# A change to a kernel

A Trainium2 kernel in raw Bass. Each change is traced through the code before it is run; then its result is given, and at the end why.

## The inputs

From the reference program:

~~~python
kernel_name = 'mk_gnn_preln_d2_gnn_r8_b52c8a'
~~~

The reference program's inputs, by name, type and shape:

~~~text
x: float32 [6250, 128]
src: int32 [106250]
dst: int32 [106250]
edge_attr_128: float32 [106250, 128]
edge_weight: float32 [106250]
L0_gnn_W_msg: float32 [384, 128]
L0_gnn_W_self: float32 [128, 128]
L1_gnn_W1_l: float32 [128, 128]
L1_gnn_b1_l: float32 [128]
L1_gnn_W1_r: float32 [128, 128]
L1_gnn_W2_l: float32 [128, 128]
L1_gnn_b2_l: float32 [128]
L1_gnn_W2_r: float32 [128, 128]
~~~

## The kernel

This version passes the check below. Parts that the changes do not touch are left out, as marked.

~~~python
from contextlib import ExitStack
import numpy as np
import concourse.bass as bass
from concourse import mybir
from concourse.alu_op_type import AluOpType as ALU
F32 = mybir.dt.float32
I32 = mybir.dt.int32
F32R = mybir.dt.float32r
BF16 = mybir.dt.bfloat16
U8 = mybir.dt.uint8
ACT = mybir.ActivationFunctionType
AX = mybir.AxisListType
N = 6250
E = 106250
D = 128
NB = 49
# ... lines 17 to 22 left out
NWC = 13
NCAND = 18
NG = 70
EPS = 1e-5
ND = 3
NPR = 8
NCOV = 6
NU = 3
NK = 4
NDG = 2
NVS = 2
# ... lines 34 to 42 stand in the diff
SUB = 8
SPE = 4
LEAD = 1
GAPS = (5, 5, 6, 4, 4, 6)
MFIRST = 1
EVERY = 3
SPACE = 3
WM = 1.5
MEND = 30
# ... lines 52 to 68 left out
NJ = 3
NR = 2
# ... lines 71 to 91 left out
CI, CIO, CI32, CP, CP32, CDUM, CTHR, CT0, CLB, CUB, CC1, CC2 = np.cumsum(
    [0, 128, 128, 32, 1, 1, 1, NWC, NWC, 1, 1, NWC]).tolist()
NCON = CC2 + NWC
KA, KB, KF, KL, KG, KH, KC = np.cumsum([0, 832, 831, 3, 3, 1, 1]).tolist()
NIDX = 2 * NT + NV + NG
NCHK = KC + NWC * NCAND
def constants():
# ... lines 99 to 112 left out
    for k in range(NWC):
# ... lines 114 to 120 left out
def layout(x, src, dst, ea, ew, wm, ws, w1l, b1, w1r, w2l, b2, w2r):
    pad = EP - E
    srcp = np.concatenate([src, np.zeros(pad, np.int32)])
    dstp = np.concatenate([dst, np.full(pad, PADN, np.int32)])
# ... lines 125 to 139 left out
    for k in range(NWC):
# ... lines 141 to 148 left out
    idx[:, 2 * NT + NV:2 * NT + NV + NG] = b3p.reshape(NG, 4).T[p // 32]
    return {
        "x": np.concatenate([x, np.zeros((NP - N, D), np.float32)]),
        "ea": np.concatenate([ea, np.zeros((pad, D), np.float32)]),
# ... lines 153 to 159 left out
        "wts": np.concatenate([ws, wm[0:D], wm[D:2 * D], wm[2 * D:], w1l.T, w1r.T, w2l.T, w2r.T], 1),
        "bia": np.ascontiguousarray(np.broadcast_to(np.concatenate([b1, b2])[None], (128, 2 * D))),
    }
def build(nc, A, out):
    ctx = ExitStack()
    def sb(name, shape, dt, where=ctx):
        return where.enter_context(nc.sbuf_tensor(name, shape, dt))
    def sem(name):
        return ctx.enter_context(nc.semaphore(name))
    def dram(name, shape, dt):
        return nc.dram_tensor(name, shape, dt, kind="Internal").ap()
    h_d = dram("h_d", (NP, D), F32)
    x1_d = dram("x1_d", (NP, D), F32)
    c_d = dram("c_d", (NB, 128, NB, 128), U8)
    cnt_d = dram("cnt_d", (NWC * 512, 1), F32)
# ... lines 175 to 177 left out
    g1_d = dram("g1_d", (NP, D), F32)
    g2_d = dram("g2_d", (NP, D), F32)
    r1_d = dram("r1_d", (NP, D), F32)
    r2_d = dram("r2_d", (NP, D), F32)
    with ctx:
        ps = [ctx.enter_context(nc.psum_tensor(f"ps{i}", [128, 512], F32)) for i in range(4)]
        pc = ctx.enter_context(nc.psum_tensor("pc", [128, 4, 512], F32))
# ... lines 185 to 187 left out
        W = sb("W", [128, 8, D], F32)
        bia = sb("bia", [128, 2, D], F32)
# ... lines 190 to 199 left out
        iota = con[:, CIO:CIO + 128]
        cnt = sb("cnt", [128, NWC], F32)
        c1f = sb("c1f", [128, NWC], F32)
        c1i = sb("c1i", [128, NWC], I32)
        wv = sb("wv", [128, 64], F32)
        vt = sb("vt", [128, 1], F32)
        pos = sb("pos", [128, 2, NWC], I32)
        invc = sb("invc", [128, NB], F32)
        drel = sb("drel", [128, NT], F32)
        OH = sb("OH", [128, 2, NCOV, 128], F32)
# ... lines 210 to 212 left out
        rowid = sb("rowid", [128, NG], F32)
        def scope(*shapes):
            with ExitStack() as part:
                return [sb(n, shape, dt, part) for n, shape, dt in shapes]
        hi, = scope(("hi", [128, NB, D], F32R))
        H = sb("H", [128, NB, D], F32)
        rows, rcm, win, wdl, wky = scope(
            ("rows", [128, NWC, 128], I32), ("rcm", [128, NWC, 128], F32), ("win", [128, NWC, 256], I32),
# ... lines 221 to 230 stand in the diff
        Kt, Dg, Sg, Pg, gT, aT, ut, xe, x2, rl, vs, mxs, sms, lns = scope(
            ("Kt", [128, NK, 4, 512], F32R), ("Dg", [128, NDG, 12, D], F32), ("Sg", [128, NDG, 12, 32], F32),
            ("Pg", [128, NPR, D], F32), ("gT", [128, 2, D], F32), ("aT", [128, 2, 512], F32),
            ("ut", [128, 2, D], F32), ("xe", [128, 2, D], F32), ("x2", [128, 4, 4, D], F32), ("rl", [128, 4, 4, D], F32),
            ("vs", [128, NVS, VB, D], F32), ("mxs", [128, NB], F32), ("sms", [128, NB], F32), ("lns", [128, NB], F32))
        slo = ExitStack()
        sdt = sb("sdt", [128, 2], I32, slo)
        swt = sb("swt", [128, 1], F32, slo)
        sdf = sb("sdf", [128, 1], F32, slo)
        sR = sb("sR", [128, 258], F32, slo)
        sdg = sb("sdg", [128, 128], F32, slo)
        sel = sb("sel", [128, 128], F32, slo)
        stp = sb("stp", [128, 128], F32, slo)
        sfm = sb("sfm", [128, 4], F32, slo)
        sid = sb("sid", [128, 1], I32, slo)
        sO = sb("sO", [128, 258], F32, slo)
        sT = sb("sT", [128, 384], F32, slo)
        sh = sb("sh", [128, 128], F32, slo)
        sx = sb("sx", [128, 128], F32, slo)
        sy = sb("sy", [128, 128], F32, slo)
        sst = sb("sst", [128, 6], F32, slo)
        smv = sb("smv", [128, 2], F32, slo)
        sv = sb("sv", [128, 8], F32, slo)
        slo.close()
        Dt = sb("Dt", [128, ND, 12, 257], F32)
        Sw = sb("Sw", [128, ND, 12, 32], F32)
        Pt = sb("Pt", [128, NPR, 257], F32)
        AB = sb("AB", [128, 2, 257], F32)
        Tb = sb("Tb", [128, 2, 384], F32)
# ... lines 260 to 275 stand in the diff
        s_lw = sem("s_lw")
        s_xc = [sem(f"s_xc{i}") for i in range(7)]
        s_c1 = sem("s_c1")
        s_rf = sem("s_rf")
        s_pos = sem("s_pos")
        s_wf = sem("s_wf")
        s_v = sem("s_v")
        s_vp = sem("s_vp")
# ... lines 284 to 293 left out
        def link(e, ins):
            chain[0] += 1
            ins.then_inc(s_dc, 1)
            e.wait_ge(s_dc, chain[0])
# ... lines 298 to 301 left out
        rec2 = A["rec"].rearrange("(e two) o -> e (two o)", two=2)
        def common_sp(e):
# ... lines 304 to 310 left out
            e.dma_start(W[:, :, :], A["wts"].rearrange("p (k f) -> p k f", f=D)).then_inc(s_lw, 16)
            e.dma_start(bia[:, :, :], A["bia"].rearrange("p (k f) -> p k f", f=D)).then_inc(s_lw, 16)
# ... lines 313 to 315 left out
        def common_dve(e):
# ... lines 317 to 319 left out
            thr = con[:, CTHR:CTHR + NWC]
            cand = chk[:, KC:KC + NWC * NCAND].rearrange("p (k c) -> p k c", c=NCAND)
            link(e, e.tensor_tensor(cnd[:, :, :], cand, thr.unsqueeze(2).broadcast_to([128, NWC, NCAND]), ALU.is_lt))
            link(e, e.tensor_reduce(cnt[:, :], cnd[:, :, :], AX.X, ALU.add))
            link(e, e.scalar_tensor_tensor(c1f[:, :], cnt[:, :], -1.0, con[:, CT0:CT0 + NWC], ALU.add, ALU.add))
            link(e, e.tensor_scalar(c1f[:, :], c1f[:, :], 0.0, None, ALU.max))
            e.tensor_copy(c1i[:, :], c1f[:, :]).then_inc(s_c1, 1)
            e.tensor_tensor(wv[:, 0:13], cnt[:, :], con[:, CC1:CC1 + NWC], ALU.is_lt)
            e.tensor_tensor(wv[:, 13:26], cnt[:, :], con[:, CC2:CC2 + NWC], ALU.is_gt)
            e.scalar_tensor_tensor(wv[:, 26:29], chk[:, KL:KL + 3], -31.0, chk[:, KF:KF + 3], ALU.add, ALU.is_gt)
            e.tensor_tensor(wv[:, 29:30], chk[:, KG:KG + 1], con[:, CLB:CLB + 1], ALU.is_lt)
            e.tensor_tensor(wv[:, 30:31], chk[:, KH:KH + 1], con[:, CUB:CUB + 1], ALU.is_gt)
            link(e, e.tensor_tensor(ck1[:, 0:831], chk[:, KA:KA + 831], chk[:, KA + 1:KA + 832], ALU.is_gt))
            e.tensor_reduce(wv[:, 31:32], ck1[:, 0:831], AX.X, ALU.add)
            e.tensor_scalar(ck2[:, 0:831], chk[:, KA:KA + 831], 2, None, ALU.arith_shift_right)
            link(e, e.tensor_scalar(ck3[:, 0:831], chk[:, KB:KB + 831], 2, None, ALU.arith_shift_right))
            link(e, e.tensor_tensor(ck1[:, 0:831], ck2[:, 0:831], ck3[:, 0:831], ALU.is_equal))
            link(e, e.tensor_reduce(wv[:, 32:33], ck1[:, 0:831], AX.X, ALU.add))
            e.tensor_reduce(vt[:, :], wv[:, 0:33], AX.X, ALU.add).then_inc(s_v, 1)
            def stats(c):
                i = c % 2
                e.wait_ge(s_xc[c], 16)
                for b in range(7):
                    last = e.bn_stats(st[:, i, b, :], H[:, 7 * c + b, :])
                link(e, last)
                for b in range(7):
                    last = e.bn_aggr(mv[:, i, b, :], st[:, i, b, :])
                link(e, last)
                e.tensor_scalar(ve[:, i, :], mv[:, i, :, 1], EPS, None, ALU.add).then_inc(s_ve, 1)
            def scale(c):
                i = c % 2
                e.wait_ge(s_sq, c + 1)
                link(e, e.reciprocal(rs[:, i, :], sd[:, i, :]))
                link(e, e.tensor_tensor(tm[:, i, :], rs[:, i, :], rs[:, i, :], ALU.mult))
                link(e, e.tensor_tensor(tm[:, i, :], tm[:, i, :], ve[:, i, :], ALU.mult))
                link(e, e.tensor_scalar(tm[:, i, :], tm[:, i, :], -0.5, 1.5, ALU.mult, ALU.add))
                if c >= 2:
                    e.wait_ge(s_ln, c - 1)
                link(e, e.tensor_tensor(rs[:, i, :], rs[:, i, :], tm[:, i, :], ALU.mult))
                e.scalar_tensor_tensor(nm[:, i, :], mv[:, i, :, 0], -1.0, rs[:, i, :], ALU.mult, ALU.mult)\
                    .then_inc(s_rs, 1)
            stats(0)
            for c in range(7):
# ... lines 363 to 368 left out
                if c == 3:
                    e.wait_ge(s_rf, 16 * NWC)
                    link(e, e.tensor_tensor(rcm[:, :, :], rows[:, :, :],
                                            thr.unsqueeze(2).broadcast_to([128, NWC, 128]), ALU.is_lt))
                    link(e, e.tensor_reduce(cnt[:, :], rcm[:, :, :], AX.X, ALU.add))
                    link(e, e.scalar_tensor_tensor(c1f[:, :], c1f[:, :], 128.0, cnt[:, :], ALU.mult, ALU.add))
                    e.tensor_copy(pos[:, 1, :], c1f[:, :])
                    e.tensor_scalar(pos[:, 0, :], c1f[:, :], 2.0, None, ALU.mult).then_inc(s_pos, 1)
        def common_act(e):
# ... lines 378 to 380 left out
            def apply(c):
                e.wait_ge(s_rs, c + 1)
                for b in range(7):
                    last = e.activation(H[:, 7 * c + b, :], H[:, 7 * c + b, :], ACT.Relu,
                                        bias=nm[:, c % 2, b:b + 1], scale=rs[:, c % 2, b:b + 1])
                last.then_inc(s_ln, 1)
# ... lines 387 to 394 left out
        def common_pool(e):
# ... lines 396 to 403 left out
            for k in range(NKW):
                e.indirect_dma_start(wwin[:, k, :], None, A["eww"],
                                     bass.IndirectOffsetOnAxis(pos[:, 1, KW + k:KW + k + 1], 0)).then_inc(s_wf, 16)
# ... lines 407 to 413 left out
        def turns():
# ... lines 415 to 500 left out
            last = sage(s2_d, g2_d, 6) + [
# ... lines 502 to 511 left out
            return [
# ... lines 513 to 520 left out
                loop(NB - 1, *last, store(out, sy[:, :])),
                once(*[(en, lambda e, b, f=f: f(e, NB - 1)) for en, f in last],
                     ("sp", lambda e, b: e.dma_start(out[128 * (NB - 1):N, :], sy[0:rest, :]))),
            ]
        def general(me):
            def run(e):
                if me in ("sp", "pool"):
                    e.wait_ge(s_hst, 16 * 7)
                if me == "pool":
                    e.wait_ge(s_wf, 16 * (NWC + NKW))
                if me == "pe":
                    e.wait_ge(s_lw, 32)
                if me == "dve":
                    e.wait_ge(s_wf, 16 * (NWC + NKW))
# ... lines 535 to 537 left out
                def body(g, n, steps, i):
                    for s, (who, f) in enumerate(steps):
                        if who == me:
# ... lines 541 to 544 left out
                            if who == "pool":
                                ins.then_inc(s_pd[g], 16)
                                own = sum(w == "pool" for w, _ in steps)
                                nth = sum(w == "pool" for w, _ in steps[:s + 1])
                                e.wait_ge(s_pd[g], i * (16 * own) + 16 * nth)
# ... lines 550 to 572 left out
        def task(name, **parts):
            for who, part in parts.items():
                for i, f in enumerate(part if isinstance(part, list) else [part]):
# ... lines 576 to 583 left out
        NGP = final[BM - 1] + 1
        GQ0 = first[BM]
        NGQ = NG - GQ0
        thr = con[:, CTHR:CTHR + NWC]
# ... lines 588 to 598 left out
        s_iv, s_tab, s_tt, s_te, s_cn, s_cr, s_jr, s_cm, s_ce, s_sq1, s_q1, s_qe, s_mm = [
            sem(n) for n in ("s_iv", "s_tab", "s_tt", "s_te", "s_cn", "s_cr", "s_jr", "s_cm", "s_ce", "s_sq1", "s_q1",
# ... lines 601 to 614 left out
            n = len(ring)
            for k in range(n):
                mine = [m for m in turns_ if m % n == k]
                if mine:
                    e.wait_ge(ring[k], 16 * (max(mine) // n + 1))
        def slots(e):
            e.wait_ge(s_li, 48)
            base = dix[:, NT:NT + NV]
            e.tensor_tensor(drel[:, :].rearrange("p (v j) -> p v j", j=3),
# ... lines 624 to 632 stand in the diff
        def windows(e):
            T = [128, NWC, 128]
            e.wait_ge(s_wf, 16 * (NWC + NKW))
            w = win[:, :, :].rearrange("p k (s two) -> p k s two", two=2)
            link(e, e.tensor_tensor(wdl[:, :, :], w[:, :, :, 1], thr.unsqueeze(2).broadcast_to(T), ALU.subtract))
            for j in range(4):
                link(e, e.tensor_scalar(wky[:, :, :], wdl[:, :, :], float(j), None, ALU.is_equal))
                link(e, e.tensor_reduce(cnq[:, :, j], wky[:, :, :], AX.X, ALU.add))
            e.sem_inc(s_cn, 1)
            link(e, e.tensor_scalar(wky[:, :, :], wdl[:, :, :], 3.0, 512.0, ALU.is_gt, ALU.mult))
            link(e, e.tensor_tensor(wdl[:, :, :], wdl[:, :, :], wky[:, :, :], ALU.add))
            link(e, e.tensor_scalar(rows[:, :, :], w[:, :, :, 0], 7, 2, ALU.arith_shift_right,
                                    ALU.logical_shift_left))
            link(e, e.tensor_tensor(wdl[:, :, :], wdl[:, :, :], rows[:, :, :], ALU.add))
            link(e, e.tensor_scalar(rows[:, :, :], w[:, :, :, 0], 127, None, ALU.bitwise_and))
            link(e, e.tensor_copy(wky[:, :, :], rows[:, :, :]))
            e.sem_inc(s_tab, 1)
        def cnt_out(e):
            e.wait_ge(s_cn, 1)
            e.dma_start(cnt_d.rearrange("(k p j) o -> p k (j o)", p=128, j=4), cnq[:, :, :]).then_inc(s_cr, 16)
            e.wait_ge(s_cr, 16)
            e.dma_start(cn49[:, :], cnt_d[0:NP, :].rearrange("(b p) o -> b (p o)", p=128)).then_inc(s_cr, 16)
        def flip_tables(i):
            src, dst = ((wdl, keyT), (wky, remT))[i % 2]
            k0 = 4 * (i // 2)
            n = min(4, NWC - k0)
            bank = hand(2, s_te, i + 1)
            def pe(e):
                if i == 0:
                    e.wait_ge(s_tab, 1)
                bank(e)
                for k in range(n):
                    last = e.transpose(ps[2][:, 128 * k:128 * k + 128], src[:, k0 + k, :], ident)
# ... lines 666 to 672 stand in the diff
            def pe(e):
                bank(e)
                for k in range(NKW):
# ... lines 676 to 688 stand in the diff
            def pe(e):
                e.wait_ge(s_cr, 32)
                bank(e)
                e.transpose(ps[2][:, 0:NB], cn49[:, :], ident[0:NB, 0:NB]).then_inc(s_tt, 1)
            def dve(e):
                e.wait_ge(s_tt, 10)
                link(e, e.tensor_scalar(invc[:, :], ps[2][:, 0:NB], 1.0, None, ALU.max))
                e.sem_inc(s_iv, 1)
                link(e, e.reciprocal(invc[:, :], invc[:, :]))
            task("flip_counts", pe=pe, dve=dve)
        def edge_rows(e, dst, s, g, sems):
            for v in range(group_tiles(g) // 3):
                e0 = 1536 * g + 384 * v
                e.dma_start(dst[:, s, 3 * v:3 * v + 3, :],
                            A["ea"][e0:e0 + 384, :].rearrange("(p j) f -> p j f", j=3)).then_inc(sems[s], 16)
        def slot_weights(e, S, s, g):
            n = group_tiles(g)
            T = [128, n, 32]
            link(e, e.tensor_tensor(S[:, s, 0:n, :], con[:, CI32:CI32 + 32].unsqueeze(1).broadcast_to(T),
                                    drel[:, 12 * g:12 * g + n].unsqueeze(2).broadcast_to(T), ALU.is_equal))
            return e.tensor_tensor(S[:, s, 0:n, :], S[:, s, 0:n, :],
                                   ew[:, 12 * g:12 * g + n].unsqueeze(2).broadcast_to(T), ALU.mult)
# ... lines 711 to 731 left out
        def level1(g):
# ... lines 733 to 735 left out
            def pe(e):
# ... lines 737 to 742 left out
                for j in range(3):
                    for i in range(nw):
                        t = 3 * i + j
                        last = e.matmul(ps[0][32 * i:32 * i + 32, 0:257], Sw[:, s, t, :], Dt[:, s, t, :],
                                        start=(j == 0), stop=(j == 2), skip_group_check=True)
                last.then_inc(s_p1, 1)
            def act(e):
                e.wait_ge(s_p1, g + 1)
                gone = [b for b in range(BM) if first[b] <= g - NPR]
# ... lines 752 to 754 left out
                e.activation(Pt[0:32 * nw, g % NPR, :], ps[0][0:32 * nw, 0:257], ACT.Copy).then_inc(s_pe, 1)
            task("level1", pe=pe, act=act)
        def load_q(x):
            s = x % 2
            def sp(e):
                if x >= 2:
                    e.wait_ge(s_q1, x - 1)
                edge_rows(e, Dq[:, :, :, 0:128], s, GQ0 + x, s_eq)
            def dve(e):
                if x >= 2:
                    e.wait_ge(s_q1, x - 1)
                slot_weights(e, Sq, s, GQ0 + x).then_inc(s_sq1, 1)
            task("load_q", sp=sp, dve=dve)
        def level1_q(x):
# ... lines 769 to 772 left out
            def pe(e):
# ... lines 774 to 776 left out
                for j in range(3):
                    for i in range(nw):
                        t = 3 * i + j
                        last = e.matmul(ps[0][32 * i:32 * i + 32, 0:129], Sq[:, s, t, :], Dq[:, s, t, :],
                                        start=(j == 0), stop=(j == 2), skip_group_check=True)
                last.then_inc(s_q1, 1)
            def act(e):
                e.wait_ge(s_q1, x + 1)
                gone = [b for b in range(BM, NB) if first[b] <= g - NPQ]
# ... lines 786 to 788 left out
                e.activation(Pq[0:32 * nw, x % NPQ, :], ps[0][0:32 * nw, 0:129], ACT.Copy).then_inc(s_qe, 1)
            task("level1_q", pe=pe, act=act)
        seq = {}
        def block_sum(b):
# ... lines 793 to 796 left out
            width, off = (257, 0) if b < BM else (129, 128)
            def rows_in(g):
                return 32 * (group_tiles(g) // 3)
            def dve(e):
                if n >= 2:
                    e.wait_ge(s_p2, n - 1)
                for i, g in enumerate(gs):
                    r = rows_in(g)
                    last = e.tensor_scalar(OH[0:r, n % 2, i, :], iota[0:r, :], 128.0 * b, rowid[0:r, g:g + 1],
                                           ALU.add, ALU.is_equal)
                last.then_inc(s_oh, 1)
            def pe(e):
# ... lines 809 to 814 left out
                for i, g in enumerate(gs):
                    r = rows_in(g)
                    rhs = Pt[0:r, g % NPR, :] if b < BM else Pq[0:r, (g - GQ0) % NPQ, :]
                    last = e.matmul(ps[1][:, 0:width], OH[0:r, n % 2, i, :], rhs, start=(i == 0),
                                    stop=(i == len(gs) - 1))
                last.then_inc(s_p2, 1)
            def act(e):
# ... lines 822 to 825 left out
                e.activation(AB[:, n % 2, off:257], ps[1][:, 0:width], ACT.Copy).then_inc(s_ab, 1)
# ... lines 827 to 832 left out
        def block_flip(b):
# ... lines 834 to 838 left out
            def pe(e):
# ... lines 840 to 843 left out
                for o, t in enumerate((AB[:, n % 2, 0:128], AB[:, n % 2, 128:256], H[:, b, :])):
                    if o or b < BM:
                        last = e.transpose(ps[1][:, 128 * o:128 * o + 128], t, ident)
                last.then_inc(s_tr, 1)
            def act(e):
                if n >= 2:
                    e.wait_ge(s_li0, n - 1)
                if b >= BM:
                    e.wait_ge(s_mm, 7 * (b - BM + 1))
                    e.activation(Tb[:, n % 2, 0:128], ps[2][:, 0:128], ACT.Copy)
                    e.wait_ge(s_tr, n + 1)
                    e.activation(Tb[:, n % 2, 128:384], ps[1][:, 128:384], ACT.Copy).then_inc(s_tb, 1)
                else:
                    e.wait_ge(s_tr, n + 1)
                    e.activation(Tb[:, n % 2, :], ps[1][:, 0:384], ACT.Copy).then_inc(s_tb, 1)
            task("block_flip", pe=pe, act=act)
        def block_mix(b):
# ... lines 861 to 863 left out
            def pe(e):
# ... lines 865 to 868 left out
                T = Tb[:, i, :]
                e.matmul(ps[3][:, 0:256], T[:, 256:384], W[:, 0:2, :].rearrange("p k f -> p (k f)"), start=True,
                         stop=False, skip_group_check=True)
                e.matmul(ps[3][:, 0:128], T[:, 0:128], W[:, 2, :], start=False, stop=False, skip_group_check=True)
                e.matmul(ps[3][:, 0:128], T[:, 128:256], W[:, 3, :], start=False, stop=True, skip_group_check=True)\
                    .then_inc(s_li0, 1)
            def product(e):
                e.wait_ge(s_li0, n + 1)
                e.wait_ge(s_xt[n % 3], 16 * (n // 3 + 1))
                e.scalar_tensor_tensor(tt[:, i, :], ps[3][:, 128:256], AB[:, i, 256:257], xt[:, n % 3, :],
                                       ALU.mult, ALU.add).then_inc(s_t1, 1)
            def add(e):
# ... lines 881 to 884 left out
                e.tensor_tensor(x1[:, n % 3, :], tt[:, i, :], ps[3][:, 0:128], ALU.add).then_inc(s_rd, 1)
# ... lines 886 to 891 left out
            def shifted(e):
# ... lines 893 to 895 left out
                e.tensor_scalar(ve[:, i, 0:1], mv[:, i, 0, 1:2], EPS, None, ALU.add).then_inc(s_x1, 1)
# ... lines 897 to 904 left out
            task("block_mix", pe=pe, dve=[product, add, moments, variance, shifted], sp=[sp], act=[act])
        def block_norm(b):
# ... lines 907 to 913 left out
            def newton1(e):
                e.wait_ge(s_t4, n + 1)
                e.scalar_tensor_tensor(tm[:, i, 0:1], rs[:, i, 0:1], ve[:, i, 0:1], rs[:, i, 0:1], ALU.mult,
                                       ALU.mult).then_inc(s_t5, 1)
            def newton2(e):
                e.wait_ge(s_t5, n + 1)
                e.tensor_scalar(tm[:, i, 0:1], tm[:, i, 0:1], -0.5, 1.5, ALU.mult, ALU.add).then_inc(s_t6, 1)
            def newton3(e):
                e.wait_ge(s_t6, n + 1)
                e.tensor_tensor(rs[:, i, 0:1], rs[:, i, 0:1], tm[:, i, 0:1], ALU.mult).then_inc(s_t7, 1)
            def bias(e):
                e.wait_ge(s_t7, n + 1)
                e.scalar_tensor_tensor(nm[:, i, 0:1], mv[:, i, 0, 0:1], -1.0, rs[:, i, 0:1], ALU.mult, ALU.mult)\
# ... lines 927 to 938 left out
        def give(L, b):
# ... lines 940 to 946 left out
            def act(e):
# ... lines 948 to 952 left out
                e.activation(hT[:, m % 2, :], ps[1][:, 384:512], ACT.Copy).then_inc(s_pv, 1)
            task("give", pe=pe, act=act)
        def give_r(L, b):
# ... lines 956 to 962 left out
            def dve(e):
# ... lines 964 to 966 left out
                e.tensor_tensor(rt[:, m % 2, :], ps[3][:, 256:384], bia[:, L, :], ALU.add).then_inc(s_pq, 1)
            def sp(e):
                e.wait_ge(s_pq, m + 1)
                e.dma_start((r1_d, r2_d)[L][128 * b:128 * b + 128, :], rt[:, m % 2, :]).then_inc(s_rr[m % 2], 16)
            task("give_r", pe=pe, dve=dve, sp=sp)
        plain_blocks = list(range(BG))
        order = []
        for i in range(NB - BM):
            take_ = plain_blocks[MEND * i // (NB - BM):MEND * (i + 1) // (NB - BM)]
            order += [BM + i] + take_ if MFIRST else take_ + [BM + i]
        order += plain_blocks[MEND:]
# ... lines 978 to 1010 stand in the diff
            k = octs[i]
            b = k // 4
            mine = b >= BM
            m = k - 4 * BM
            n = count_blocks.index(b) if b < BG else None
            def pe(e):
                e.wait_ge(s_jr, i + 1)
                if t >= 2:
                    e.wait_ge(s_ce, t - 1)
# ... lines 1020 to 1033 stand in the diff
                    e.wait_ge(s_cs[n % 2], 16 * (n // 2))
                e.wait_ge(s_cm, t + 1)
                if mine and b > BM:
                    e.wait_ge(s_mm, 7 * (b - BM))
                o = 32 * (k % 4) + 16 * v
                dst = Mt[:, :, o:o + 16] if mine else Cb[:, n % 2, :, o:o + 16]
                src = pc[:, 2 * (t % 2):2 * (t % 2) + 2, :].rearrange("p x (w c) -> p (x w) c", c=256)[:, :, 0:196]
                e.activation(dst.rearrange("p q (w d) -> p w q d", d=4),
                             src.rearrange("p w (q d) -> p w q d", d=4), ACT.Copy).then_inc(s_ce, 1)
# ... lines 1043 to 1052 left out
        def weigh(b, j):
            bank = hand(2, s_iv, 1) if j == 0 else None
            def pe(e):
                if j == 0:
                    bank(e)
                    e.wait_ge(s_ce, 2 * (octs.index(4 * b + 3) + 1))
                    if b == BM:
                        e.wait_ge(s_ln, 7)
                for q in range(7 * j, 7 * j + 7):
                    last = e.matmul(ps[2][:, 0:128], H[:, q, :], Mt[:, q, :], start=(q == 0), stop=(q == NB - 1))
                last.then_inc(s_mm, 1)
# ... lines 1064 to 1067 left out
        s_gg = [sem(f"s_gg{i}") for i in range(NDG)]
# ... lines 1069 to 1077 left out
        late_q = [(BM - 1) // 7]
# ... lines 1079 to 1109 left out
        def cast(t):
# ... lines 1111 to 1113 left out
            def go(e):
                if t < NK:
                    e.wait_ge(s_p1, NGP)
                e.wait_ge(s_u[i % NU], 16 * (i // NU + 1))
                if t >= NK:
                    e.wait_ge(s_dm, t - NK + 1)
                dst = Kt[:, t % NK, 0:q1 - q0, 0:128 * n].rearrange("p q (b d) -> p q b d", d=128)
                src = Ut[:, i % NU, 0:n, q0:q1, :].rearrange("p b q d -> p q b d")
                if unit_by[t] == "dve":
                    e.tensor_copy(dst, src).then_inc(s_kv, 1)
                else:
                    e.activation(dst, src, ACT.Copy).then_inc(s_ka, 1)
            task("cast", **{unit_by[t]: go})
        def split_load(L, x):
            n = 7 * L + x
            j = QO[L][x]
# ... lines 1130 to 1135 stand in the diff
                e.dma_start(sp7[:, n % 2, :, :], blocks((g1_d, g2_d)[L])[:, 7 * j:7 * j + 7, :])\
                    .then_inc(s_s7[n % 2], 16)
            task("split_load", sp=sp)
        def split(L, x):
            n = 7 * L + x
            j = QO[L][x]
            sl = slice(7 * j, 7 * j + 7)
            def free(e):
                e.wait_ge(s_s7[n % 2], 16 * (n // 2 + 1))
                if L == 0:
                    e.wait_ge(s_tr, max(seq[b] for b in range(7 * j, 7 * j + 7)) + 1)
                    e.wait_ge(s_mm, 7 * (NB - BM))
                else:
                    e.wait_ge(s_dm, 2 * (NI - NQG + QO[0].index(j) + 1))
            def act(e):
                free(e)
                e.activation(hi[:, sl, :], sp7[:, n % 2, :, :], ACT.Copy).then_inc(s_hl, 1)
            def dve(e):
                free(e)
                e.wait_ge(s_hl, n + 1)
                e.tensor_tensor(lo[:, sl, :], sp7[:, n % 2, :, :], hi[:, sl, :].bitcast(F32), ALU.subtract)\
                    .then_inc(s_hv, 1)
            task("split", act=act, dve=dve)
        def dense(t):
# ... lines 1160 to 1165 left out
            def pe(e):
# ... lines 1167 to 1174 left out
                for j in range(q0, q1):
                    q = QG * qg + j
                    for part in (hi, lo):
                        last = e.matmul(pc[:, k % 2, 0:n], part[:, q, :], Kt[:, t % NK, j - q0, 0:n],
                                        start=(x == 0 and t % 2 == 0 and j == 0 and part is hi),
                                        stop=(x == 6 and j == 6 and part is lo))
                last.then_inc(s_dm, 1)
            task("dense", pe=pe)
        ll_of_chunk = {}
        def take(k):
            n = 128 * len(chunks[k % NCK])
            def dve(e):
# ... lines 1187 to 1189 left out
                e.tensor_copy(aT[:, k % 2, 0:n], pc[:, k % 2, 0:n]).then_inc(s_ge, 1)
            task("take", dve=dve)
        def gather(L, x):
# ... lines 1193 to 1195 left out
            s = z % NDG
            T = [128, n, 32]
            def pool(e):
# ... lines 1199 to 1203 left out
                if z >= NDG:
                    e.wait_ge(s_g1, z - NDG + 1)
                for t in range(n):
                    c = 12 * g + t
                    e.indirect_dma_start(Dg[:, s, t, :], None, (g1_d, g2_d)[L],
                                         bass.IndirectOffsetOnAxis(idx[:, c:c + 1], 0)).then_inc(s_gg[s], 16)
            def dve(e):
# ... lines 1211 to 1213 left out
                if z >= NDG:
                    e.wait_ge(s_g1, z - NDG + 1)
                e.tensor_tensor(Sg[:, s, 0:n, :], con[:, CI32:CI32 + 32].unsqueeze(1).broadcast_to(T),
                                drel[:, 12 * g:12 * g + n].unsqueeze(2).broadcast_to(T), ALU.is_equal)\
# ... lines 1218 to 1220 left out
        tot = [0] * NDG
        for z in range(2 * NGG):
            tot[z % NDG] += 16 * group_tiles(groups[z % NGG])
            gcount[z] = tot[z % NDG]
        gsum_of = {}
        def gather1(L, x):
# ... lines 1227 to 1229 left out
            s = z % NDG
            bank = hand(0, s_ge1, z + 1)
            def pe(e):
# ... lines 1233 to 1235 left out
                for j in range(3):
                    for i in range(nw):
                        last = e.matmul(ps[0][32 * i:32 * i + 32, 0:D], Sg[:, s, 3 * i + j, :], Dg[:, s, 3 * i + j, :],
                                        start=(j == 0), stop=(j == 2), skip_group_check=True)
                last.then_inc(s_g1, 1)
            def act(e):
# ... lines 1242 to 1249 left out
                e.activation(Pg[0:32 * nw, x % NPR, :], ps[0][0:32 * nw, 0:D], ACT.Copy).then_inc(s_ge1, 1)
            task("gather1", pe=pe, act=act)
        gll = {}
        def gather_sum(L, b):
# ... lines 1254 to 1258 left out
            def dve(e):
# ... lines 1260 to 1262 left out
                for i, g in enumerate(gs):
                    n = rows_in(g)
                    last = e.tensor_scalar(OH[0:n, y % 2, i, :], iota[0:n, :], 128.0 * b, rowid[0:n, g:g + 1],
                                           ALU.add, ALU.is_equal)
                last.then_inc(s_go2, 1)
            bank = hand(1, s_gv, y + 1)
            def pe(e):
# ... lines 1270 to 1272 left out
                for i, g in enumerate(gs):
                    n = rows_in(g)
                    last = e.matmul(ps[1][:, 0:D], Pg[0:n, groups.index(g) % NPR, :], OH[0:n, y % 2, i, :],
                                    start=(i == 0), stop=(i == len(gs) - 1))
                last.then_inc(s_g2, 1)
            def act(e):
# ... lines 1279 to 1281 left out
                e.activation(gT[:, y % 2, :], ps[1][:, 0:D], ACT.Copy).then_inc(s_gv, 1)
# ... lines 1283 to 1287 left out
        def load_terms(L, bs, kind):
# ... lines 1289 to 1295 left out
            def sp(e):
# ... lines 1297 to 1299 left out
                if n < 2 and L == 0:
                    e.wait_ge(s_p2, NB)
                    e.wait_ge(s_mm, 7 * (NB - BM))
                b0, b1 = 128 * bs[0], 128 * bs[-1] + 128
                e.dma_start(rl[:, slot, 0:len(bs), :], blocks((r1_d, r2_d)[L][b0:b1, :])).then_inc(s_rl[slot], 16)
                if L == 1:
                    e.dma_start(x2[:, slot, 0:len(bs), :], blocks(x1_d[b0:b1, :])).then_inc(s_xl[slot], 16)
# ... lines 1307 to 1309 left out
        def apply_w(L, b):
# ... lines 1311 to 1337 left out
            def dve(e):
# ... lines 1339 to 1347 left out
                ins = e.scalar_tensor_tensor(u, p, invc[:, b:b + 1], rl[:, slot, o, :], ALU.mult, ALU.add)
                if L == 0:
                    ins.then_inc(s_y, 1)
                else:
                    ins.then_inc(s_y, 1)
                    e.wait_ge(s_y, m + 1)
                    e.tensor_reduce(mxs[:, b:b + 1], u, AX.X, ALU.max, negate=True).then_inc(s_mx, 1)
# ... lines 1355 to 1357 left out
                    if v >= NVS and w == 0:
                        e.wait_ge(s_out[v % NVS], 16 * vplan_dmas[v - NVS])
                    e.scalar_tensor_tensor(vs[:, v % NVS, w, :], u, mxs[:, b:b + 1], x2[:, slot, o, :],
                                           ALU.add, ALU.add).then_inc(s_v2, 1)
            def act(e):
# ... lines 1363 to 1367 left out
                else:
# ... lines 1369 to 1371 left out
                    e.activation(xe[:, mine % 2, :], u, ACT.Exp, bias=mxs[:, b:b + 1],
                                 accum_out=sms[:, mine:mine + 1]).then_inc(s_ex, 1)
# ... lines 1374 to 1377 left out
        def finish_log(v):
            m0, m1 = VB * v, min(VB * v + VB, NB)
            def act(e):
                e.wait_ge(s_ex, m1)
                e.activation(lns[:, m0:m1], sms[:, m0:m1], ACT.Ln).then_inc(s_lg, 1)
            task("finish_log", act=act)
        def finish(v):
# ... lines 1385 to 1393 left out
            def dve(e):
                e.wait_ge(s_lg, v + 1)
                e.wait_ge(s_v2, m1)
                for m in range(m0, m1):
                    last = e.tensor_scalar(vs[:, v % NVS, m - m0, :], vs[:, v % NVS, m - m0, :], lns[:, m:m + 1], None,
                                           ALU.subtract)
                last.then_inc(s_o, 1)
            def sp(e):
                e.wait_ge(s_o, v + 1)
                for o, b, n in runs:
                    if b == NB - 1:
                        e.dma_start(out[128 * b:N, :], vs[0:N - 128 * b, v % NVS, o, :]).then_inc(s_out[v % NVS], 16)
                    else:
                        e.dma_start(blocks(out[128 * b:128 * (b + n), :]), vs[:, v % NVS, o:o + n, :])\
                            .then_inc(s_out[v % NVS], 16)
# ... lines 1409 to 1495 left out
        for g in range(NGP):
            for u in range(SUB):
# ... lines 1498 to 1504 left out
                part = (g - G0 + (u + 1) / SUB) / (NGP - GE - G0)
# ... lines 1506 to 1598 left out
        def direct(me):
            def run(e):
# ... lines 1601 to 1603 left out
                if me == "sp":
                    for v in (nfin[0] - 2, nfin[0] - 1):
                        e.wait_ge(s_out[v % NVS], 16 * vplan_dmas[v])
# ... lines 1607 to 1641 left out
~~~

## The check

Each version is built for the chip and then run in the instruction-level simulator with its race detector on. The run must end, and the outputs must be finite and agree with the reference within bounds. A version can fail by a data race, a semaphore race, a deadlock, NaN or inf, wrong values, a read of memory that it has not written, or a refusal by the build. The simulator fills memory that was never written with NaN and refuses most reads of bytes that still belong to an earlier tile.

## Change 1, to the kernel above

~~~diff
--- before.py
+++ after.py
@@ -34,9 +34,10 @@
 VB = 8
 BG = 38
 BM = 39
-NPQ = 8
+NPQ = 6
 KW = BM // 4
 NKW = 13 - KW
+NMW = 32 * (NB - BM)
 START0 = 15
 G0 = 1
 GE = 4
@@ -221,10 +222,13 @@
             ("wdl", [128, NWC, 128], F32), ("wky", [128, NWC, 128], F32))
         lo, Ut, sp7 = scope(("lo", [128, NB, D], F32R), ("Ut", [128, NU, 4, QG, 128], U8), ("sp7", [128, 2, 7, D], F32))
         Cb = sb("Cb", [128, 2, NB, 128], U8)
-        Jt = sb("Jt", [128, NJ, 2, 196, 4], BF16)
-        Rt = sb("Rt", [128, NR, 4, 128, 4], BF16)
-        RW = sb("RW", [128, 2, 3, 2, 128, 4], BF16)
-        i196 = sb("i196", [128, 196, 4], BF16)
+        Jt = sb("Jt", [128, NJ, 8, 196], BF16)
+        Rt = sb("Rt", [128, NR, 16, 128], BF16)
+        RW = sb("RW", [128, 2, 2, 8, 128], BF16)
+        Sq = sb("Sq", [128, 2, 12, 32], F32)
+        i196 = sb("i196", [128, 196], BF16)
+        cn49 = sb("cn49", [NB, 128], F32)
+        cnq = sb("cnq", [128, NWC, 4], F32)
         chk, ck1, ck2, ck3, cnd = scope(
             ("chk", [128, NCHK], I32), ("ck1", [128, 832], F32), ("ck2", [128, 832], I32), ("ck3", [128, 832], I32),
             ("cnd", [128, NWC, NCAND], F32))
@@ -260,16 +264,13 @@
         xt = sb("xt", [128, 3, 128], F32)
         x1 = sb("x1", [128, 3, 128], F32)
         tt = sb("tt", [128, 2, 128], F32)
-        keyT = sb("keyT", [128, NWC * 128], BF16)
-        remT = sb("remT", [128, NWC * 128], BF16)
-        cn49 = sb("cn49", [NB, 128], F32)
-        cnq = sb("cnq", [128, NWC, 4], F32)
-        wp = sb("wp", [128, 3, NKW * 128], BF16)
+        keyT = sb("keyT", [128, NB * 32, 2], BF16)
+        remT = sb("remT", [128, NB * 32, 2], BF16)
+        wp = sb("wp", [128, 3, NMW, 2], BF16)
         Dq = sb("Dq", [128, 2, 12, 129], F32)
-        Sq = sb("Sq", [128, 2, 12, 32], F32)
         Pq = sb("Pq", [128, NPQ, 129], F32)
         dix, wwin, wre = scope(("dix", [128, NIDX - NT], I32), ("wwin", [128, NKW, 128], F32),
-                               ("wre", [128, NKW * 128], F32))
+                               ("wre", [128, NMW], F32))
         Mt = sb("Mt", [128, NB, 128], F32)
         s_ld = sem("s_ld")
         s_li = sem("s_li")
@@ -624,9 +625,8 @@
                             dix[:, 0:NT].rearrange("p (v j) -> p v j", j=3),
                             base.unsqueeze(2).broadcast_to([128, NV, 3]), ALU.subtract)
             e.tensor_scalar(rowid[:, :], dix[:, NT + NV:NT + NV + NG], con[:, CP32:CP32 + 1], None, ALU.add)
-            e.tensor_copy(i196[:, 0:128, :], iota.unsqueeze(2).broadcast_to([128, 128, 4]))
-            e.tensor_scalar(i196[:, 128:196, :], iota[:, 0:68].unsqueeze(2).broadcast_to([128, 68, 4]), 128.0, None,
-                            ALU.add)
+            e.tensor_copy(i196[:, 0:128], iota)
+            e.tensor_scalar(i196[:, 128:196], iota[:, 0:68], 128.0, None, ALU.add)
             e.memset(Dq[:, :, :, 128:129], 1.0)
             link(e, e.memset(Dt[:, :, :, 256:257], 1.0))
             e.sem_inc(s_one, 1)
@@ -666,7 +666,9 @@
                 last.then_inc(s_tt, 1)
             def act(e):
                 e.wait_ge(s_tt, i + 1)
-                e.activation(dst[:, 128 * k0:128 * (k0 + n)], ps[2][:, 0:128 * n], ACT.Copy).then_inc(s_te, 1)
+                c = min(128 * n, 32 * NB - 128 * k0)
+                e.activation(dst[:, 128 * k0:128 * k0 + c, :],
+                             ps[2][:, 0:c].unsqueeze(2).broadcast_to([128, c, 2]), ACT.Copy).then_inc(s_te, 1)
             task("flip_tables", pe=pe, act=act)
         def flip_weights():
             bank = hand(2, s_te, 9)
@@ -676,13 +678,15 @@
                     last = e.transpose(ps[2][:, 128 * k:128 * k + 128], wwin[:, k, :], ident)
                 last.then_inc(s_tt, 1)
             def dve(e):
+                o = 32 * BM - 128 * KW
+                T = [128, NMW, 2]
                 e.wait_ge(s_tt, 9)
-                link(e, e.tensor_copy(wp[:, 0, :], ps[2][:, 0:128 * NKW]))
-                link(e, e.tensor_tensor(wre[:, :], ps[2][:, 0:128 * NKW], wp[:, 0, :], ALU.subtract))
+                link(e, e.tensor_copy(wp[:, 0, :, :], ps[2][:, o:o + NMW].unsqueeze(2).broadcast_to(T)))
+                link(e, e.tensor_tensor(wre[:, :], ps[2][:, o:o + NMW], wp[:, 0, :, 0], ALU.subtract))
                 e.sem_inc(s_te, 1)
-                link(e, e.tensor_copy(wp[:, 1, :], wre[:, :]))
-                link(e, e.tensor_tensor(wre[:, :], wre[:, :], wp[:, 1, :], ALU.subtract))
-                link(e, e.tensor_copy(wp[:, 2, :], wre[:, :]))
+                link(e, e.tensor_copy(wp[:, 1, :, :], wre[:, :].unsqueeze(2).broadcast_to(T)))
+                link(e, e.tensor_tensor(wre[:, :], wre[:, :], wp[:, 1, :, 0], ALU.subtract))
+                link(e, e.tensor_copy(wp[:, 2, :, :], wre[:, :].unsqueeze(2).broadcast_to(T)))
             task("flip_weights", pe=pe, dve=dve)
         def flip_counts():
             bank = hand(2, s_iv, 1)
@@ -978,33 +982,36 @@
         octs = [4 * b + o for b in order for o in range(4)]
         count_blocks = [b for b in order if b < BG]
         parts = [(i, v) for i in range(len(octs)) for v in range(2)]
+        def pairs(t):
+            return t.rearrange("p w (c two) -> p w c two", two=2)
+        def every(t, n):
+            t = t.rearrange("p (c two) -> p c two", two=2)
+            return t.unsqueeze(1).broadcast_to([128, n, t.shape[1], 2])
+        def each(t, n):
+            return t.unsqueeze(2).broadcast_to([128, t.shape[1], n, 2])
         def hot(i):
             k = octs[i]
             mine = k >= 4 * BM
             def dve(e):
                 if i == 0:
                     e.wait_ge(s_te, 8)
-                R = Rt[:, i // 2 % NR, :, :, :]
+                R = Rt[:, i // 2 % NR, :, :]
                 if i % 2 == 0:
                     if i >= 2 * NR:
                         e.wait_ge(s_cm, 2 * (i - 2 * NR + 2))
-                    rem = remT[:, 8 * k:8 * k + 16].rearrange("p (g w) -> p g w", w=4)
-                    link(e, e.tensor_tensor(R, i196[:, 0:128, :].unsqueeze(1).broadcast_to([128, 4, 128, 4]),
-                                            rem.unsqueeze(2).broadcast_to([128, 4, 128, 4]), ALU.is_equal))
+                    link(e, e.tensor_tensor(pairs(R), every(i196[:, 0:128], 16), each(remT[:, 8 * k:8 * k + 16, :], 64),
+                                            ALU.is_equal))
                 if mine:
                     m = k - 4 * BM
                     if m >= 2:
                         e.wait_ge(s_cm, 2 * (octs.index(k - 2) + 1))
-                    o = 8 * k - 128 * KW
-                    for part in range(3):
-                        wt = wp[:, part, o:o + 8].rearrange("p (g w) -> p g w", w=4)
-                        e.tensor_tensor(RW[:, m % 2, part, :, :, :], R[:, 2 * (i % 2):2 * (i % 2) + 2, :, :],
-                                        wt.unsqueeze(2).broadcast_to([128, 2, 128, 4]), ALU.mult)
+                    own = R[:, 8 * (i % 2):8 * (i % 2) + 8, :]
+                    for part, to in ((1, RW[:, m % 2, 0, :, :]), (2, RW[:, m % 2, 1, :, :]), (0, own)):
+                        e.tensor_tensor(pairs(to), pairs(own), each(wp[:, part, 8 * m:8 * m + 8, :], 64), ALU.mult)
                 if i >= NJ:
                     e.wait_ge(s_cm, 2 * (i - NJ + 1))
-                key = keyT[:, 8 * k:8 * k + 8].rearrange("p (g w) -> p g w", w=4)
-                e.tensor_tensor(Jt[:, i % NJ, :, :, :], i196[:, :, :].unsqueeze(1).broadcast_to([128, 2, 196, 4]),
-                                key.unsqueeze(2).broadcast_to([128, 2, 196, 4]), ALU.is_equal).then_inc(s_jr, 1)
+                e.tensor_tensor(pairs(Jt[:, i % NJ, :, :]), every(i196[:, :], 8), each(keyT[:, 8 * k:8 * k + 8, :], 98),
+                                ALU.is_equal).then_inc(s_jr, 1)
             task("hot", dve=dve)
         def count(t):
             i, v = parts[t]
@@ -1020,14 +1027,14 @@
                 for j in range(4):
                     w = 4 * v + j
                     dst = pc[:, 2 * (t % 2) + j // 2, 256 * (j % 2):256 * (j % 2) + 196]
-                    J = Jt[:, i % NJ, w // 4, :, w % 4]
+                    J = Jt[:, i % NJ, w, :]
+                    own = Rt[:, i // 2 % NR, w + 8 * (i % 2), :]
                     if mine:
-                        for part in range(3):
-                            last = e.matmul(dst, RW[:, m % 2, part, w // 4, :, w % 4], J, start=(part == 0),
-                                            stop=(part == 2))
+                        e.matmul(dst, own, J, start=True, stop=False)
+                        e.matmul(dst, RW[:, m % 2, 0, w, :], J, start=False, stop=False)
+                        last = e.matmul(dst, RW[:, m % 2, 1, w, :], J, start=False, stop=True)
                     else:
-                        r = w + 8 * (i % 2)
-                        last = e.matmul(dst, Rt[:, i // 2 % NR, r // 4, :, r % 4], J, start=True, stop=True)
+                        last = e.matmul(dst, own, J, start=True, stop=True)
                 last.then_inc(s_cm, 1)
             def act(e):
                 if i % 4 == 0 and not mine and n >= 2:
@@ -1130,6 +1137,7 @@
             def sp(e):
                 if n == 0:
                     all_counts(e)
+                    e.wait_ge(s_q1, NGQ)
                 stored(e, s_gs, [turn_of[L, b] for b in range(7 * j, 7 * j + 7)])
                 if n >= 2:
                     e.wait_ge(s_hv, n - 1)
~~~

### Trace

1. The hunks in order.
 - Constants: `NPQ` 8 to 6; new `NMW` = 32·(49−39) = 320.
 - First SBUF group: `Jt`, `Rt`, `RW`, `i196` reshaped; `Sq`, `cn49`, `cnq` moved up, before the `chk` and `Kt` scopes.
 - Second SBUF group: `keyT`, `remT`, `wp` hold each value twice; `wre` is 320 wide; the moved names leave.
 - `slots`: `i196` is written as a flat [128,196].
 - `flip_tables`: ACT writes doubled columns from `ps[2]`, clipped to 1568.
 - `flip_weights`: DVE reads 320 columns of `ps[2]` from offset `o`.
 - `hot`: helpers `pairs`, `every`, `each`; weight part 0 is multiplied into `Rt` in place, parts 1 and 2 go to `RW`.
 - `count`: operands are now contiguous, in the order own, RW 0, RW 1.
 - `split_load`: for n == 0, SP also waits `s_q1 >= NGQ`.

2. `flip_tables` indices. i//2 gives k0 = 0, 4, 8, 12 and n = 4, 4, 4, 1. `c = min(128 * n, 32 * NB - 128 * k0)` gives 512, 512, min(512, 544) = 512, and min(128, 32) = 32. The last column is 1536+32 = 1568, the size of `keyT`. The largest k is 195 and `8 * k + 8` = 1568, so every read is of a written column. ACT reads PSUM and writes bf16 to SBUF, both legal.

3. `flip_weights`. KW = 9, so `o` = 1248−1152 = 96 and the slice is 96:416 of 512 transposed columns. `wp` is read at `8 * m` with m = k−156 in 0..39, ending at 320. Each RAW step is inside `link`. The subtract has one PSUM input and one SBUF input, which the PSUM page of the Trainium skill permits. This closes.

4. `hot` shapes. `pairs(R)` is [128,16,64,2]; `every(i196[:, 0:128], 16)` is [128,16,64,2]; `each(remT[:, 8 * k:8 * k + 16, :], 64)` is [128,16,64,2]. The Jt instruction has [128,8,98,2] for all three operands. Real keys reach 4·48+3 = 195, exact in bf16, and `i196` holds 0..195.

5. Does the in-place multiply destroy the one-hot too soon? The loop order is parts 1, 2, then 0 with `to` = `own`, so both RW products take the unweighted row first. An odd i uses rows 8..15, untouched by the even trip's multiply. Blocks have four octets, so both octets of a pair are weighted or neither is. PE reads the half only after `s_jr` reaches i+1, raised by the later Jt instruction on the same engine. Reuse waits `s_cm >= 2 * (i - 2 * NR + 2)`: at i = 4 that is 2, which covers parts t = 0 and 1 (octet 0) only; octet 1 needs 4.

6. Correction of that number: 4−4+2 = 2, and 2·2 = 4. The wait is for 4, covering octets 0 and 1, exactly the two in the slot. It closes. `count` issues start, middle, stop into one destination before the next destination starts, so a later start in the bank cannot harm an open group.

7. `NPQ` = 6. `NCOV` = 6 bounds a block's groups, and `gone` demands consumption only for `first[b] <= g - NPQ`. A block spanning six groups fits. Whether PE issues each `block_sum` early enough is settled in left-out lines, so a deadlock is neither shown nor excluded.

8. Layout of the first group. `scope` enters its tensors and closes, so the next allocation begins at the same base; call it P. `rows, rcm, win, wdl, wky` and then `lo, Ut, sp7` both start at P, and so does `Cb`.
 - QG: `dense` uses `q = QG * qg + j` with a stop at `x == 6 and j == 6` over 49 blocks, so QG = 7.
 - `lo` = 49·128·4 = 25088. `Ut` = 3·4·7·128 = 10752, ending at 35840. `sp7` = 2·7·128·4 = 7168, ending at 43008.
 - Before: Cb 12544, Jt 9408, Rt 8192, RW 12288, i196 1568; the end is 44000. `Kt` began at P+44000, 992 bytes above `sp7`.
 - After: Cb 12544; Jt to 21952; Rt to 30144; RW 2·2·8·128·2 = 8192, to 38336; Sq 3072, to 41408; i196 392, to 41800; cn49 512, to 42312; cnq 208, to 42520.
 - So `chk`, `Kt` and `Dt` now begin near P+42520, or P+42560 with 32-byte rounding. `sp7` still ends at P+43008.

9. What are the shared 448 to 488 bytes? In `sp7` they are the tail of slot 1, row 6, about the last 112 to 122 floats. In `Kt` they are slot 0, q index 0, about the first 112 to 122 columns. In `Dt` they are the start of slot 0. `Kt` and `sp7` are both live through the dense phase, so the old separation mattered.

10. Is some order left between them?
 - Writer of `sp7` slot 1: `split_load` with n odd. Its printed waits are `all_counts` and `s_q1 >= NGQ` at n == 0, `stored(e, s_gs, ...)`, and `e.wait_ge(s_hv, n - 1)`. None counts `s_dm`, `s_kv` or `s_ka`.
 - Writer of `Kt` slot 0: `cast(t)` for t = 0, 4, 8, ... It waits `s_p1 >= NGP`, `s_u`, and `s_dm >= t - NK + 1`. None counts `s_s7`, `s_hl` or `s_hv`.
 - Reader of `Kt` slot 0: `dense(t)`, which consumes it x by x.

 For n = 5 the load's `s_hv` wait covers only the splits through n = 3 on DVE, and the load may land while `dense(4)` reads the shared columns. For n = 7 and up, the load waits for seven g2 blocks to be stored, while casts of further chunks go on filling slot 0. The L == 1 wait on `s_dm` stands in `split`'s `free`, on the readers, not on the DMA that writes.

11. Could engine program order repair it? Even if ACT ran all layer-0 splits before any cast, DVE's reads and the later DMAs for n = 7, 9, 11, 13 would remain. Here the `sp7` load on SP is ordered against the casts only by semaphores, and the printed ones name no cast. The suspicion stands: unordered write against write, and DMA write against PE read.

12. Remaining aliases, briefly. `Sq` at 38336..41408 overlaps the tail of `wky` (33280..39936). `load_q` has no wait for x < 2, so that rests on DVE task order, left out. `Sq` against `sp7` is what the new `s_q1` wait covers, because `level1_q` is the last reader of `Sq`. `cn49` and `cnq` lie beyond `wky`. In the second group `rl` and `x2` now lie over `keyT`, `remT` and `wp`; they are loaded late, and their leading waits are partly left out. The second group grows by 1832 bytes against 1480 saved above, a net of 352; the total cannot be formed.

13. Weighing. The arithmetic of the reshaped tables closes in steps 2 to 6. The certain fault is one of layout: the first group shrank below `lo + Ut + sp7`, so `Kt` slot 0 shares bytes with `sp7` slot 1 during the dense phase, and no printed wait orders the two. It could also spoil values, but a race detector should meet the unordered accesses first. Less likely are a deadlock from the smaller ring and a refusal for space. The forecast is a data race.

Verdict before the run: it fails with a data race (chance of passing: 12 in 100).

### Result

The version read memory that it had not written, or went out of bounds.

~~~text
RuntimeError: Attempt to read data for sbuf tensor Dt (id: 87) accessed memory that's potentially conflicting with
  - sp7 (line 167, 
~~~

## Trying a fix

Steps 8 and 9 found this. The message, cut after "line 167,", names `Dt` and `sp7`: `Dt` starts near P+42520, `sp7` ends at P+43008. Moving `wp` (3840 bytes) behind `cnq` pushes `Dt` and `Kt` clear, and its last reader precedes the last plain counts.

~~~diff
--- before.py
+++ after.py
@@ -230,4 +230,5 @@
         cn49 = sb("cn49", [NB, 128], F32)
         cnq = sb("cnq", [128, NWC, 4], F32)
+        wp = sb("wp", [128, 3, NMW, 2], BF16)
         chk, ck1, ck2, ck3, cnd = scope(
             ("chk", [128, NCHK], I32), ("ck1", [128, 832], F32), ("ck2", [128, 832], I32), ("ck3", [128, 832], I32),
@@ -267,5 +268,4 @@
         keyT = sb("keyT", [128, NB * 32, 2], BF16)
         remT = sb("remT", [128, NB * 32, 2], BF16)
-        wp = sb("wp", [128, 3, NMW, 2], BF16)
         Dq = sb("Dq", [128, 2, 12, 129], F32)
         Pq = sb("Pq", [128, NPQ, 129], F32)
~~~

`Dt`, `chk` and `Kt` now begin near P+46360, above the end of `sp7`, and the total is unchanged. `sp7` now covers the head of `wp`, which `hot` reads before the last plain counts; `all_counts` likely orders that. The late tensors `mxs`, `sms` and `lns` come to lie over `Dq` and `Pq`. The left-out task order behind `Sq` over `wky`, and the ring of six, remain the main risks. Chance of passing: 76 in 100.

The patched version passed the check.

The pass confirms the layout cure; the patched version was not run on a chip. Nothing of the change is given up and no wait is added. The new overlap of `sp7` with the head of `wp` rests on `all_counts`, whose body is left out; the forecast calls that order likely. `Sq` still lies over `wky`, and `load_q` prints no wait for x < 2: a wait there would make that order explicit.

## Why change 1 failed

The deciding rule comes from the check's own text: most reads of bytes that still belong to an earlier tile are refused. The message names `Dt` as the tensor read and `sp7` as the one in conflict. Before the change the layout alone protected `Dt`, with 992 bytes between. No printed wait of `split_load` counts `s_p1`, which is raised when `level1` has read `Dt`. That the load was the other access is likely.

On a chip, if the DMA lands first, the matmul reads g1 data as rows gathered from `h_d`: likely harm, not run. The Trainium skill's overview page calls unsynchronised access to the same memory a real hazard.

The trace in hindsight. Step 10 went wrong by following only `Kt`. Step 9 had listed "the start of slot 0" of `Dt`, but no step set the `Dt` reads in `level1` against the `sp7` load. The cast of `Kt` prints `e.wait_ge(s_p1, NGP)`, while the `split_load` hunk adds only `e.wait_ge(s_q1, NGQ)`. That contrast points to the earlier pair.

Step 13 assumed that "a race detector should meet the unordered accesses first". The check's own text lists a refused read of bytes that belong to an earlier tile, so an overlap of two named tensors could end as a refused read.

The second fault, `Kt` over `sp7`, was a real overlap, though its failure was not run. The patched version does not have it, since `Kt` starts more than 3300 bytes above the end of `sp7`. The sums in steps 8 and 12 recount correctly.

To carry over. When a change resizes tensors in one of several allocation runs that share a base, recompute where every later tensor starts against the end of each sibling run. For each new overlap, check that every use of the tensor needed first is ordered before the other tensor's first write. An overlap with that order is sound; without it, this simulator may report a refused read rather than a data race.
